# A change to a kernel

A Trainium2 kernel in raw Bass. Each change is traced through the code before it is run; then its result is given, and at the end why.

## The inputs

From the reference program:

~~~python
kernel_name = 'mk_adaln_ffn_d1_seqx_r8_2f0212'
~~~

The reference program's inputs, by name, type and shape:

~~~text
x: float32 [128, 32, 512]
itok_B_78_3631: int32 [128]
L0_cond_log_dt: float32 [32]
L0_cond_C: float32 [32, 64, 2]
L0_cond_log_A_real: float32 [32, 64]
L0_cond_A_imag: float32 [32, 64]
L0_cond_D: float32 [32]
L0_ffn_gate_w: float32 [1376, 512]
L0_ffn_up_w: float32 [1376, 512]
L0_ffn_down_w: float32 [512, 1376]
L0_ffn_gate_w_scale: float32 []
L0_ffn_up_w_scale: float32 []
L0_ffn_down_w_scale: float32 []
L0_ffn_gate_in_scale: float32 []
L0_ffn_up_in_scale: float32 []
L0_ffn_down_in_scale: float32 []
~~~

## The kernel

This version passes the check below. Parts that the changes do not touch are left out, as marked.

~~~python
from contextlib import ExitStack
import math
import numpy as np
import concourse.bass as bass
from concourse import mybir
F32 = mybir.dt.float32
F32R = mybir.dt.float32r
BF16 = mybir.dt.bfloat16
I32 = mybir.dt.int32
U16 = mybir.dt.uint16
ALU = mybir.AluOpType
ACT = mybir.ActivationFunctionType
P = 128
B, C, L = 128, 32, 512
N = 64
I = 1376
HB = 4
NBLK = C // HB
TOK = HB * B
LB = L // P
CH = -(-I // P)
TAIL = I - (CH - 1) * P
PAIRS = (CH + 1) // 2
KA, KB = 16, 32
ANGLE, DECAY, SIN, SIN_HALF = 13, 14, 3, 7
M = KB + KA
JC = C // 2
FIRST = 2
LATE = JC - FIRST
LEN0, UNIT, STEPS = M + 1, M + 1 + 4, M + 1 + 4 + KA
CONSTS = STEPS + M
PADK = P - 1
ROW = 640
SHORT = L - P
K_GROUPS = [slice(0, FIRST), slice(FIRST, 6), slice(6, JC)]
WARM = (1, 1, 8, 2)
EARLY, MIDDLE = 2 * P, 5 * P
READ = 1
EMPTY = 2
UP20 = 2.0 ** 20
HALF_CODE = 2.0 ** -60
Y_SCALE, H_SCALE = 2.0 ** -80, 2.0 ** -20
CODE = 2.0 ** -120
CODES_PER_HIGH, MIDDLE_OF_HIGH = 2.0 ** -4, 2.0 ** -5
HIGH_PER_CODE = 16.0
LOWEST = float(0x8000 + 16 * 0x7E)
TOP = 448.0
MAGIC = 1.5 * 2.0 ** 23
# ... lines 49 to 52 left out
TURN = 6.283185
PI2_1 = 6.28125
PI2_2 = 2 * math.pi - PI2_1
PI_IN = 3.1415925
SQ = 32
SQUARES = [(i, j) for j in range(TAIL // SQ) for i in range(P // SQ)]
def width(c):
    return P if c < CH - 1 else TAIL
def pair_rows(e):
    return (P, 2) if e < PAIRS - 1 else (TAIL, 1)
def adaln_ffn_kernel(nc, xT, xn, params, scales, unit, stepped, wg_d, wu_d, wd_d, out):
    kpad = nc.dram_tensor("kpad_scratch", (C, ROW), F32, kind="Internal")
    toep_d = bass.AP(kpad, 0, [[HB * ROW, NBLK], [1, P], [ROW, HB], [1, L]])
    with ExitStack() as ctx:
        def sb(name, shape, dt=F32):
            return ctx.enter_context(nc.sbuf_tensor(name, shape, dt))
        def sem(name):
            return ctx.enter_context(nc.semaphore(name))
        def bank(name):
            return ctx.enter_context(nc.psum_tensor(name, [P, 512], F32))
        gate_ps = [bank(f"gate_ps{i}") for i in range(2)]
        up_ps = [bank(f"up_ps{i}") for i in range(2)]
        down_ps = [bank(f"down_ps{i}") for i in range(2)]
        y_ps = [bank(f"y_ps{i}") for i in range(2)]
        wg = sb("wg", [P, LB, I], BF16)
        wu = sb("wu", [P, LB, I], BF16)
        wd = sb("wd", [P, CH, L], BF16)
        prm = sb("prm", [P, 6 * JC + CONSTS])
        sl = sb("sl", [P, 6 + B])
        dsk, cst = prm[:, 5 * JC:6 * JC], prm[:, 6 * JC:]
        scl, leni = sl[:, 0:6], sl[:, 6:].bitcast(I32)
        lenf = sb("lenf", [P, B])
        mask = sb("mask", [P, LB, B])
        fac = sb("fac", [P, 10])
        R_GATE, R_UP, S_GATE, S_UP, S_DOWN, R_DOWN, T_UP, D_GATE, D_UP = range(9)
        sm = sb("sm", [P, 40, JC])
        zrow = sb("zrow", [C, P])
        toep = [sb(f"toep{i}", [P, HB, L]) for i in range(2)]
# ... lines 91 to 98 left out
        sil = [sb(f"sil{i}", [P, TOK]) for i in range(2)]
        hv = [sb(f"hv{i}", [P, 2, TOK]) for i in range(3)]
        hq = [sb(f"hq{i}", [P, CH, TOK], BF16) for i in range(2)]
        by_token = sb("by_token", [P, 1, HB * TAIL], BF16)
        turned_32 = sb("turned_32", [P, HB, TAIL], BF16)
        def inside(tile, lo, *shape):
            flat = tile[:].rearrange("p a b -> p (a b)")
            flat = flat if flat.dtype == F32 else flat.bitcast(F32)
            flat = flat[:, lo:lo + math.prod(shape)]
            if len(shape) == 3:
                return flat.rearrange("p (j t m) -> p j t m", t=shape[1], m=shape[2])
            return flat.rearrange("p (j m) -> p j m", m=shape[1])
        turns, whole = inside(res[0], 0, JC, M), inside(res[0], JC * M, JC, M)
        wave = inside(res[1], 0, JC, 2, M)
        dec = inside(hq[0], 0, JC, M)
        unit_tile = inside(hq[0], JC * M, 1, P + FIRST * KB)
        one_by_one = unit_tile[:, :, 0:P]
        dsk_first = unit_tile[:, 0, P:].rearrange("p (j b) -> p j b", b=KB)
        by_step = inside(hq[0], JC * M + P + FIRST * KB, LATE, M)[0:LATE]
        decay_t = inside(hq[0], JC * M + P + FIRST * KB + LATE * M, 1, P)[0:LATE]
        gu, gv = inside(hq[1], 0, JC, 2, KA), inside(hq[1], 2 * JC * KA, JC, 2, KA)
        gk = inside(hq[1], 4 * JC * KA, JC, 2, KA)
        krow = inside(hq[1], 6 * JC * KA, C, KB)[0:KA]
        halves = [slice(0, N), slice(N, P)]
        params_in, scales_in = sem("params_in"), sem("scales_in")
        gate_in, up_in = sem("gate_in"), sem("up_in")
        middle_in, weights_in, down_in = sem("middle_in"), sem("weights_in"), sem("down_in")
        xt_in = [sem(f"xt_in{i}") for i in range(2)]
        conv_in = [sem(f"conv_in{i}") for i in range(2)]
        copied = [sem(f"copied{i}") for i in range(2)]
        added = [sem(f"added{i}") for i in range(2)]
        xlast_in = sem("xlast_in")
        chain = sem("chain")
        zeros_set, zeros_in, k_stored = sem("zeros_set"), sem("zeros_in"), [sem(f"k_stored{i}") for i in range(len(K_GROUPS))]
        toep_first = [sem(f"toep_first{m}") for m in range(2 * HB)]
        unit_in, decay_ready, dec_ready = sem("unit_in"), sem("decay_ready"), sem("dec_ready")
        turned_ready, turned_copied, dec_arg_ready = sem("turned_ready"), sem("turned_copied"), sem("dec_arg_ready")
        angle_ready, sines_ready = sem("angle_ready"), sem("sines_ready")
        turns_ready, abs_turns_ready, wave_ready = sem("turns_ready"), sem("abs_turns_ready"), sem("wave_ready")
        g_ready, scales_ready, fac_ready = sem("g_ready"), sem("scales_ready"), sem("fac_ready")
        gain_chain, norm_ready, gain_ready = sem("gain_chain"), sem("norm_ready"), sem("gain_ready")
        k_ready, k_copied = sem("k_ready"), sem("k_copied")
        k_first = sem("k_first")
        x_high, x_split = sem("x_high"), sem("x_split")
        taps_high, taps_split = sem("taps_high"), sem("taps_split")
        gate_ready, up_ready, silu_done = sem("gate_ready"), sem("up_ready"), sem("silu_done")
        prod_done, h_coded = sem("prod_done"), sem("h_coded")
        h_bounded, hq_ready = sem("h_bounded"), sem("hq_ready")
        y_ready, yv_done, y_coded = sem("y_ready"), sem("yv_done"), sem("y_coded")
        y_bounded, yq_ready = sem("y_bounded"), sem("yq_ready")
        tail_turned, tail_moved = sem("tail_turned"), sem("tail_moved")
        down_ready, out_done, last_done = sem("down_ready"), sem("out_done"), sem("last_done")
        stored = sem("stored")
        def at_least(eng, s, v):
            if not (isinstance(v, int) and v <= 0):
                eng.wait_ge(s, v)
        def splits_to(g, pair):
            return 1 if isinstance(g, int) and g == 0 else 2 * (g - 1) + pair + 1
        def k_in_bank(i, half):
            js = K_GROUPS[i]
            bank, lo = (down_ps, gate_ps, down_ps)[i][half], (0, 0, 2 * KB)[i]
            return bank[0:KA, lo:lo + (js.stop - js.start) * KB].rearrange("p (j b) -> p j b", b=KB)
        def rows_of_k(i, half):
            return krow[:].rearrange("p (j f) b -> p j f b", f=2)[:, K_GROUPS[i], half]
        def late_half(part):
            return slice(FIRST + part * LATE // 2, FIRST + (part + 1) * LATE // 2)
        def arg_in_bank(part):
            return gate_ps[part][:, 0:LATE // 2 * M].rearrange("p (j m) -> p j m", m=M)
        def high(ap):
            return ap.bitcast(U16).rearrange("p a (b s) -> p a b s", s=2)[:, :, :, 1]
        def yq_of(par, h):
            return yq[par][:, :, :, h * B:(h + 1) * B].rearrange("p v k b -> p (v k) b")
        def hq_of(par, e):
            w, k = pair_rows(e)
            return hq[par][0:w, 2 * e:2 * e + k, :]
        def last_bank(t, cols):
            return gate_ps[0] if cols.start else (down_ps[0], down_ps[1], y_ps[0], y_ps[1])[t]
        block = ctx.enter_context(nc.Block())
        @block.sync
        def _(sp):
            sp.dma_start(prm[:], params).then_inc(params_in, 16)
            sp.dma_start(sl[:], scales).then_inc(scales_in, 16)
            sp.wait_ge(zeros_set, 1)
            sp.dma_start(bass.AP(kpad, 0, [[ROW, C], [1, PADK]]), zrow[:, 0:PADK]).then_inc(zeros_in, 16)
            sp.dma_start(unit_tile[:, 0], unit).then_inc(unit_in, 16)
            sp.dma_start(by_step, stepped).then_inc(unit_in, 16)
            def load_x_t(g, par):
                sp.dma_start(xt[par][:], xT[g]).then_inc(xt_in[par], 16)
            def load_toep(g, par):
                sp.dma_start(toep[par][:], toep_d[g]).then_inc(conv_in[par], 16)
            def copy_x(g, par):
                sp.dma_start(out[:, bass.ts(g, HB), :], xn[:, bass.ts(g, HB), :]).then_inc(copied[par], 16)
            load_x_t(0, 0)
            load_x_t(1, 1)
            def store_k(b):
                lo, n = 2 * K_GROUPS[b].start, 2 * (K_GROUPS[b].stop - K_GROUPS[b].start)
                if b:
                    sp.wait_ge(k_copied, 2 * b)
                else:
                    sp.wait_ge(k_first, 2)
                sp.dma_start(bass.AP(kpad, lo * ROW + PADK, [[KB, KA], [ROW, n], [1, KB]]),
                             krow[:, lo:lo + n, :]).then_inc(k_stored[b], 16)
            store_k(0)
            sp.wait_ge(zeros_in, 16)
            sp.wait_ge(k_stored[0], 16)
            for h in range(HB):
                sp.dma_start(toep[0][:, h], toep_d[0, :, h]).then_inc(toep_first[h], 16)
            store_k(1)
            sp.wait_ge(k_stored[1], 16)
            for h in range(HB):
                sp.dma_start(toep[1][:, h], toep_d[1, :, h]).then_inc(toep_first[HB + h], 16)
            sp.wait_ge(y_ready, HB)
            load_toep(2, 0)
            load_x_t(2, 0)
            store_k(2)
            sp.wait_ge(k_stored[2], 16)
            for g in range(NBLK - 2):
                if g + 3 < NBLK:
                    sp.wait_ge(y_ready, HB * (g + 2))
                    load_x_t(g + 3, (g + 3) % 2)
                    load_toep(g + 3, (g + 3) % 2)
                if g == 0:
                    copy_x(0, 0)
                else:
                    sp.wait_ge(added[(g - 1) % 2], 16 * ((g - 1) // 2 + 1))
                copy_x(g + 1, (g + 1) % 2)
            sp.wait_ge(y_ready, HB * (NBLK - 1))
            sp.dma_start(xt[0][:], xn[:, HB * (NBLK - 1):HB * NBLK, :]).then_inc(xlast_in, 16)
            for t, part, cols in LAST_PARTS:
                sp.wait_ge(last_done, t + part + 1)
                sp.dma_start(out[:, HB * (NBLK - 1) + t, cols], xt[0][:, t, cols]).then_inc(stored, 16)
            sp.wait_ge(stored, 16 * len(LAST_PARTS))
        @block.gpsimd
        def _(pool):
            nc.gpsimd.memset(zrow[:], 0.0).then_inc(zeros_set, 1)
            pool.wait_ge(zeros_in, 16)
            pool.wait_ge(scales_in, 16)
            pool.dma_start(wg[:, :, 0:EARLY], wg_d[:, :, 0:EARLY]).then_inc(gate_in, 16)
            pool.dma_start(wu[:, :, 0:EARLY], wu_d[:, :, 0:EARLY]).then_inc(up_in, 16)
            def s(i, n=1):
                return sm[:, i:i + n, :]
            pool.wait_ge(decay_ready, 1)
            nc.gpsimd.tensor_tensor(s(27), s(9), s(9), ALU.mult).then_inc(gain_chain, 1)
            nc.gpsimd.tensor_tensor(s(31, 2), s(37, 2), s(9).broadcast_to([P, 2, JC]), ALU.mult).then_inc(gain_chain, 1)
            pool.wait_ge(gain_chain, 1)
            nc.gpsimd.tensor_tensor(s(27), s(27), s(28), ALU.add).then_inc(norm_ready, 1)
            pool.wait_ge(gain_chain, 2)
            nc.gpsimd.tensor_tensor(s(33), s(31), s(30), ALU.subtract)
            nc.gpsimd.tensor_tensor(s(34), s(29), s(32), ALU.add).then_inc(gain_ready, 1)
            pool.wait_ge(toep_first[1], 16)
            pool.dma_start(wg[:, :, EARLY:MIDDLE], wg_d[:, :, EARLY:MIDDLE]).then_inc(middle_in, 16)
            pool.dma_start(wu[:, :, EARLY:MIDDLE], wu_d[:, :, EARLY:MIDDLE]).then_inc(middle_in, 16)
            pool.dma_start(wg[:, :, MIDDLE:], wg_d[:, :, MIDDLE:]).then_inc(weights_in, 16)
            pool.dma_start(wu[:, :, MIDDLE:], wu_d[:, :, MIDDLE:]).then_inc(weights_in, 16)
            pool.wait_ge(toep_first[2 * HB - 1], 16)
            pool.dma_start(wd[:, 0:CH - 1, :],
                           wd_d[0:(CH - 1) * P, :].rearrange("(k p) n -> p k n", p=P)).then_inc(down_in, 16)
            pool.dma_start(wd[0:TAIL, CH - 1, :], wd_d[(CH - 1) * P:I, :]).then_inc(down_in, 16)
            def move_tail(g, par):
                at_least(pool, down_ready, READ + HB * (g - 1))
                pool.wait_ge(tail_turned, g + 1)
                for i, j in SQUARES:
                    to = hq[par][SQ * j:SQ * (j + 1), CH - 1, :].rearrange("p (t b) -> p t b", t=HB)
                    nc.gpsimd.tensor_copy(to[:, :, SQ * i:SQ * (i + 1)],
                                          turned_32[SQ * i:SQ * (i + 1), :, SQ * j:SQ * (j + 1)]).then_inc(tail_moved, 1)
            def add_to_x(g, par, half):
                move_tail(g, par)
                at_least(pool, out_done, EMPTY + HB * (g + 1))
                at_least(pool, copied[par], 16 * (half + 1))
                pool.dma_start(out[:, bass.ts(g, HB), :], res[par][:], accum_op=ALU.add).then_inc(added[par], 16)
            for g in range(NBLK - 1):
                add_to_x(g, g % 2, g // 2)
            pool.wait_ge(added[0], 16 * (NBLK // 2))
            pool.wait_ge(added[1], 16 * (NBLK // 2 - 1))
        @block.scalar
        def _(act):
            act.wait_ge(zeros_set, 1)
            nc.scalar.activation(sil[0][0:C, 0:1], zrow[:, 0:1], ACT.Exp)
            act.wait_ge(params_in, 16)
            act.wait_ge(decay_ready, 1)
            for j in range(FIRST):
                nc.scalar.activation(dec[:, j], cst[:, 0:M], ACT.Exp, scale=sm[:, DECAY, j:j + 1]).then_inc(dec_ready, 1)
            act.wait_ge(turned_ready, 1)
            nc.scalar.copy(decay_t[:, 0], y_ps[0][0:LATE, 0:P]).then_inc(turned_copied, 1)
            act.wait_ge(angle_ready, 1)
            nc.scalar.activation(sm[:, SIN, :], sm[:, ANGLE, :], ACT.Sin)
            nc.scalar.activation(sm[:, SIN_HALF, :], sm[:, ANGLE, :], ACT.Sin, scale=0.5).then_inc(sines_ready, 1)
            def waves(i):
                js = K_GROUPS[i]
                act.wait_ge(turns_ready, i + 1)
                nc.scalar.activation(whole[:, js], turns[:, js], ACT.Abs).then_inc(abs_turns_ready, 1)
                nc.scalar.activation(wave[:, js, 1], turns[:, js], ACT.Sin, scale=-TURN)
                act.wait_ge(abs_turns_ready, i + 1)
                nc.scalar.activation(wave[:, js, 0], whole[:, js], ACT.Sin, bias=cst[:, M:M + 1],
                                     scale=-TURN).then_inc(wave_ready, 1)
            def copy_k(i):
                for half in range(2):
                    act.wait_ge(k_ready, 2 * i + half + 1)
                    nc.scalar.copy(rows_of_k(i, half), k_in_bank(i, half)).then_inc(k_copied, 1)
            waves(0)
            for part in range(2):
                act.wait_ge(dec_arg_ready, part + 1)
                nc.scalar.activation(dec[:, late_half(part)], arg_in_bank(part), ACT.Exp).then_inc(dec_ready, 1)
            act.wait_ge(fac_ready, 1)
            nc.scalar.activation(sil[0][:, 0:1], fac[:, 0:1], ACT.Silu)
            waves(1)
            waves(2)
            copy_k(1)
            def high_x(g, par, half, pair):
                at_least(act, xt_in[par], 16 * (half + 1))
                at_least(act, y_ready, HB * (g - 1) + 2 * pair + 2)
                nc.scalar.copy(xh[pair][:], xt[par][:, 2 * pair:2 * pair + 2]).then_inc(x_high, 1)
            def high_taps(g, par, half, pair):
                at_least(act, conv_in[par], 16 * half)
                at_least(act, y_ready, HB * (g - 1) + 2 * pair + 2)
                nc.scalar.copy(th[pair][:], toep[par][:, 2 * pair:2 * pair + 2, 0:SHORT]).then_inc(taps_high, 1)
            def code_y(g, par, h):
                m = HB * g + h
                at_least(act, yv_done, m + 1)
                at_least(act, up_ready, CH * (g - 1))
                values = high(yv[h % 2][:]).rearrange("p v (k b) -> p (v k) b", k=LB)
                nc.scalar.activation(yq_of(par, h).bitcast(U16), values, ACT.Copy, bias=MIDDLE_OF_HIGH,
                                     scale=CODES_PER_HIGH).then_inc(y_coded, 1)
            def code_h(g, par, e, n):
                w, k = pair_rows(e)
                at_least(act, prod_done, n)
                if e == 0:
                    at_least(act, down_ready, READ + HB * (g - 1))
                nc.scalar.activation(hq_of(par, e).bitcast(U16), high(hv[e % 3][0:w, 0:k]), ACT.Copy,
                                     bias=MIDDLE_OF_HIGH, scale=CODES_PER_HIGH).then_inc(h_coded, 1)
            def code_tail(n):
                at_least(act, prod_done, n)
                nc.scalar.activation(by_token[:].bitcast(U16), high(hv[(PAIRS - 1) % 3][:, 0:1, 0:HB * TAIL]), ACT.Copy,
                                     bias=MIDDLE_OF_HIGH, scale=CODES_PER_HIGH).then_inc(h_coded, 1)
            def down_scaled(g, par, half, t):
                if t == 0:
                    at_least(act, copied[par], 16 * (half + 1))
                at_least(act, down_ready, READ + HB * g + t + 1)
                from_bank = y_ps[t % 2] if isinstance(g, int) and g == NBLK - 2 and t >= 2 else down_ps[t % 2]
                nc.scalar.activation(res[par][:, t, :], from_bank[:], ACT.Copy,
                                     scale=fac[:, S_DOWN:S_DOWN + 1]).then_inc(out_done, 1)
            def slots(g, par, half, first, ahead):
                splits = FIRST_SPLITS if first else SPLITS
                for c in range(CH):
                    n = CH * g + c
                    b = (par + c) % 2
                    w, cols = (P, HB * TAIL) if ahead and c == CH - 1 else (width(c), TOK)
                    at_least(act, gate_ready, n + 1)
                    at_least(act, prod_done, n - 1)
                    nc.scalar.activation(sil[b][0:w, 0:cols], gate_ps[b][0:w, 0:cols], ACT.Silu,
                                         scale=fac[0:w, S_GATE:S_GATE + 1]).then_inc(silu_done, 1)
                    if c in OUT_SLOTS[:-1] and not first:
                        down_scaled(g - 1, 1 - par, half - (1 - par), OUT_SLOTS.index(c))
                    if c == 1 and not first:
                        code_tail(n - 1)
                    if c and c % 2 == 0:
                        code_h(g, par, c // 2 - 1, n)
                    if ahead and c in CODE_PLAN:
                        code_y(g + 1, 1 - par, CODE_PLAN[c])
                    if ahead == 2 and c in splits:
                        high_x(g + 2, par, half + 1, splits[c])
                    if ahead == 2 and c - 1 in splits:
                        high_taps(g + 2, par, half + 1, splits[c - 1])
                    if c == OUT_SLOTS[-1] and not first:
                        down_scaled(g - 1, 1 - par, half - (1 - par), HB - 1)
            act.wait_ge(scales_ready, 1)
            def high_x_first(g, pair):
                act.wait_ge(xt_in[g], 16)
                at_least(act, y_ready, HB * g)
                nc.scalar.copy(xh[pair][:], xt[g][:, 2 * pair:2 * pair + 2]).then_inc(x_high, 1)
            def high_taps_first(g, pair):
                act.wait_ge(toep_first[HB * g + 2 * pair], 16)
                act.wait_ge(toep_first[HB * g + 2 * pair + 1], 16)
                nc.scalar.copy(th[pair][:], toep[g][:, 2 * pair:2 * pair + 2, 0:SHORT]).then_inc(taps_high, 1)
            high_x_first(0, 1)
            high_taps_first(0, 1)
            code_y(0, 0, 0)
            code_y(0, 0, 1)
            code_y(0, 0, 2)
            high_x_first(1, 1)
            code_y(0, 0, 3)
            high_taps_first(1, 1)
            copy_k(2)
            slots(0, 0, 0, True, 2)
            for stored_k in k_stored:
                act.wait_ge(stored_k, 16)
            for j in range((NBLK - 4) // 2):
                slots(2 * j + 1, 1, j, False, 2)
                slots(2 * j + 2, 0, j + 1, False, 2)
            slots(NBLK - 3, 1, NBLK // 2 - 2, False, 2)
            slots(NBLK - 2, 0, NBLK // 2 - 1, False, 1)
            slots(NBLK - 1, 1, NBLK // 2 - 1, False, 0)
            code_h(NBLK - 1, 1, PAIRS - 1, CH * NBLK)
        @block.tensor
        def _(pe):
            pe.wait_ge(params_in, 16)
            def unit_terms(i):
                js = K_GROUPS[i]
                for half in range(2):
                    row = slice(N * half, N * half + 1)
                    unit_row = cst[row, UNIT:UNIT + KA]
                    if i == 0:
                        nc.tensor.matmul(k_in_bank(0, half), unit_row, dsk_first[row], start=True, stop=False)
                    else:
                        nc.tensor.matmul(k_in_bank(i, half)[:, :, 0], unit_row, dsk[row, js],
                                         start=False, stop=True).then_inc(k_ready, 1)
            def k_of(i):
                js = K_GROUPS[i]
                pe.wait_ge(g_ready, i + 1)
                for j in range(js.start, js.stop):
                    for t in range(2):
                        for half, rows in enumerate(halves):
                            last = i == 0 and j == js.stop - 1 and t == 1
                            mm = nc.tensor.matmul(k_in_bank(i, half)[:, j - js.start], gk[rows, j, t],
                                                  wave[rows, j, t, 0:KB], start=(i > 0 and j == js.start and t == 0),
                                                  stop=last)
                            if last:
                                mm.then_inc(k_ready, 1)
                if i:
                    unit_terms(i)
            def warm_small(count):
                for n in range(count):
                    nc.tensor.matmul(y_ps[n % 2][:, 0:6 * JC + CONSTS], prm[:, 0:P], prm[:], start=True, stop=True)
            def warm(count):
                for n in range(count):
                    nc.tensor.matmul(y_ps[n % 2][:], wg[:, 0, 0:P], wg[:, 0:2, 0:EARLY], start=True, stop=True)
            pe.wait_ge(unit_in, 32)
            pe.wait_ge(decay_ready, 1)
            nc.tensor.matmul(y_ps[0][0:LATE, 0:P], sm[:, DECAY, FIRST:], one_by_one[:, 0], start=True,
                             stop=True).then_inc(turned_ready, 1)
            pe.wait_ge(turned_copied, 1)
            for part in range(2):
                js = slice(part * LATE // 2, (part + 1) * LATE // 2)
                nc.tensor.matmul(arg_in_bank(part), decay_t[:, 0], by_step[:, js], start=True,
                                 stop=True).then_inc(dec_arg_ready, 1)
            unit_terms(0)
            warm_small(WARM[0])
            k_of(0)
            warm_small(WARM[1])
            pe.wait_ge(gate_in, 16)
            warm(WARM[2])
            k_of(1)
            warm(WARM[3])
            def conv_whole(g, h):
                pe.wait_ge(toep_first[HB * g + h], 16)
                if h == 0:
                    pe.wait_ge(xt_in[g], 16)
                at_least(pe, yv_done, HB * g + h - 1)
                for d in (0, 1, 3, 2):
                    last = nc.tensor.matmul(y_ps[h % 2][:, d * P:L], toep[g][:, h, d * P:(d + 1) * P],
                                            xt[g][:, h, 0:L - d * P], start=(d == 0), stop=(d == 2))
                last.then_inc(y_ready, 1)
            def conv_low_taps_last(g, h):
                pair, q = h // 2, h % 2
                pe.wait_ge(x_split, splits_to(g, pair))
                pe.wait_ge(taps_high, splits_to(g, pair))
                pe.wait_ge(yv_done, HB * g + h - 1)
                for taps, xs in ((th, xh), (th, xl), (toep, xt), (tl, xh)):
                    if taps is tl:
                        pe.wait_ge(taps_split, splits_to(g, pair))
                    for d in (3,) if taps is toep else (0, 1, 2):
                        cols, rest = slice(d * P, (d + 1) * P), slice(0, L - d * P)
                        ch = (g, h) if taps is toep else (pair, q)
                        last = nc.tensor.matmul(y_ps[q][:, d * P:L], taps[ch[0]][:, ch[1], cols], xs[ch[0]][:, ch[1], rest],
                                                start=(taps is th and xs is xh and d == 0), stop=(taps is tl and d == 2))
                last.then_inc(y_ready, 1)
            def conv(g, par, h, distances):
# ... lines 466 to 471 left out
                for d in distances:
                    cols, rest = slice(d * P, (d + 1) * P), slice(0, L - d * P)
                    if d == 3:
                        nc.tensor.matmul(y_ps[q][:, 3 * P:L], toep[par][:, h, cols], xt[par][:, h, rest],
                                         start=False, stop=False)
                        continue
                    for n, (taps, xs) in enumerate(((th, xh), (th, xl), (tl, xh))):
                        last = nc.tensor.matmul(y_ps[q][:, d * P:L], taps[pair][:, q, cols], xs[pair][:, q, rest],
                                                start=(d == 0 and n == 0), stop=(d == 2 and n == 2))
                if d == 2:
                    last.then_inc(y_ready, 1)
            def down_part(g, par, c):
                for t, k in DOWN_ORDER[HB * c:HB * (c + 1)]:
# ... lines 485 to 489 left out
                    if k == 0:
                        at_least(pe, out_done, EMPTY + HB * g + t - 1)
                    mm = nc.tensor.matmul(down_ps[t % 2][:], hq[par][0:w, k, t * P:(t + 1) * P],
                                          wd[0:w, k, :], start=(k == 0), stop=(k == CH - 1))
                    if k == CH - 1:
                        mm.then_inc(down_ready, 1)
            def wide_down_part(g, par, c):
                lo = sum(WIDE_COUNTS[:c])
                for t, k in WIDE_ORDER[lo:lo + WIDE_COUNTS[c]]:
                    w = width(k)
                    if t == 0 and k == CH - 1:
# ... lines 501 to 505 left out
                    if k == 0 and t >= 2:
                        pe.wait_ge(yv_done, HB * NBLK)
                    mm = nc.tensor.matmul((y_ps if t >= 2 else down_ps)[t % 2][:], hq[par][0:w, k, t * P:(t + 1) * P],
                                          wd[0:w, k, :], start=(k == 0), stop=(k == CH - 1))
                    if k == CH - 1:
                        mm.then_inc(down_ready, 1)
            def by_channels(h, last):
                pe.wait_ge(yq_ready, last + 1)
                cols = slice(h * B, (last + 1) * B)
                for c in range(2):
                    for ps, wt, version, ready in ((gate_ps, wg, 0, gate_ready), (up_ps, wu, 1, up_ready)):
                        for k in range(LB):
                            mm = nc.tensor.matmul(ps[c][:, cols], wt[:, k, c * P:(c + 1) * P],
                                                  yq[0][:, version, k, cols], start=(k == 0), stop=(k == LB - 1))
                        if last == HB - 1:
                            mm.then_inc(ready, 1)
            def beside(g, par, c, down, ahead):
                for step, h, distances in (CONV_PLAN if down else FIRST_CONV_PLAN).get(c, ()):
                    if step <= ahead:
                        conv(g + step, (par + step) % 2, h, distances)
                if down and not ahead:
                    wide_down_part(g - 1, 1 - par, c)
                elif down:
                    down_part(g - 1, 1 - par, c)
            def tail_by_token(par, b):
                for ps, wt, version, ready in ((gate_ps, wg, 0, gate_ready), (up_ps, wu, 1, up_ready)):
                    for t in range(HB):
                        for k in range(LB):
                            mm = nc.tensor.matmul(ps[b][:, t * TAIL:(t + 1) * TAIL], yq[par][:, version, k, t * P:(t + 1) * P],
                                                  wt[:, k, (CH - 1) * P:], start=(k == 0), stop=(k == LB - 1))
                    mm.then_inc(ready, 1)
            def slots(g, par, down, ahead):
                for c in range(CH):
                    n = CH * g + c
                    b = (par + c) % 2
                    w = width(c)
                    if not (isinstance(n, int) and n < 2):
                        if c * P == MIDDLE and not down:
                            pe.wait_ge(weights_in, 32)
                        at_least(pe, silu_done, n - 1)
                        at_least(pe, prod_done, n - 1)
                        if ahead and c == CH - 1:
                            tail_by_token(par, b)
                            beside(g, par, c, down, ahead)
                            continue
                        for lo, hi in (((0, HB - 1), (HB - 1, HB)) if c == 0 else ((0, HB),)):
                            if c == 0 and hi == HB:
                                beside(g, par, c, down, ahead)
                            if c == 0:
                                at_least(pe, yq_ready, HB * g + hi)
                            cols = slice(lo * B, hi * B)
                            for ps, wt, version, ready in ((gate_ps, wg, 0, gate_ready), (up_ps, wu, 1, up_ready)):
                                for k in range(LB):
                                    mm = nc.tensor.matmul(ps[b][0:w, cols], wt[:, k, c * P:c * P + w],
                                                          yq[par][:, version, k, cols], start=(k == 0), stop=(k == LB - 1))
                                if hi == HB:
                                    mm.then_inc(ready, 1)
                    if c or not down:
                        beside(g, par, c, down, ahead)
            conv_whole(0, 0)
            conv_whole(0, 1)
            conv_low_taps_last(0, 2)
            conv_low_taps_last(0, 3)
            k_of(2)
            pe.wait_ge(k_copied, 2)
            pe.wait_ge(up_in, 16)
            by_channels(0, 1)
            conv_whole(1, 0)
            conv_whole(1, 1)
            by_channels(2, 3)
            pe.wait_ge(middle_in, 32)
            slots(0, 0, False, 2)
            pe.wait_ge(k_copied, 2 * (len(K_GROUPS) - 1))
            pe.wait_ge(down_in, 32)
            with pe.Fori(0, (NBLK - 4) // 2) as j:
                slots(2 * j + 1, 1, True, 2)
                slots(2 * j + 2, 0, True, 2)
            slots(NBLK - 3, 1, True, 2)
            slots(NBLK - 2, 0, True, 1)
            slots(NBLK - 1, 1, True, 0)
            full = slice(0, L)
            for t, chunks, cols in ((0, range(6), full), (1, range(6), full), (0, range(6, 8), full), (1, range(6, 8), full),
                                    (2, range(6), full), (0, range(8, CH), full), (1, range(8, CH), full),
                                    (2, range(6, CH), full), (3, range(CH), slice(0, 3 * P)),
                                    (3, range(CH), slice(3 * P, L))):
                for k in chunks:
                    w = width(k)
                    if t == 0:
                        pe.wait_ge(hq_ready, PAIRS * (NBLK - 1) + k // 2 + 1)
                    if k == 0:
                        pe.wait_ge(out_done, EMPTY + HB * (NBLK - 2) + t + 1)
                    mm = nc.tensor.matmul(last_bank(t, cols)[:, cols], hq[1][0:w, k, t * P:(t + 1) * P],
                                          wd[0:w, k, cols], start=(k == 0), stop=(k == CH - 1))
                    if k == CH - 1:
                        mm.then_inc(down_ready, 1)
        @block.vector
        def _(dve):
            v = nc.vector
            done = [0]
            def did(ins):
                done[0] += 1
                ins.then_inc(chain, 1)
                return done[0]
            def after(tag):
                dve.wait_ge(chain, tag)
            def link(ins):
                after(did(ins))
            def s(i, n=1):
                return sm[:, i:i + n, :]
            def f(i):
                return fac[:, i:i + 1]
            def sc(i):
                return scl[:, i:i + 1]
            v.memset(fac[:], 0.0).then_inc(out_done, EMPTY)
            dve.wait_ge(params_in, 16)
            pr = prm[:, 0:5 * JC].rearrange("p (f h) -> p f h", f=5)
            ai, cc = pr[:, 2:3, :], pr[:, 3:5, :]
            dt, ar, decay = s(8), s(9), s(DECAY)
# ... lines 624 to 628 left out
            def both(ap):
                return ap.broadcast_to([P, 2, JC])
            ex, ek, er, eq, two_k = pr[:, 0:2, :], s(0, 2), s(2, 2), s(4, 2), s(6, 2)
            e = did(v.tensor_scalar(ex, ex, -87.0, 88.0, ALU.max, ALU.min))
# ... lines 633 to 673 left out
            after(a)
            a = did(v.tensor_scalar(s(17), s(15), float(KB), None, ALU.mult))
            dve.wait_ge(decay_ready, 1)
            b = did(v.tensor_scalar(x, decay, -87.0, None, ALU.max))
            def in_steps(ap):
                return ap.rearrange("p j (t m) -> p j t m", m=KA)
            def tau_by_j(js):
                return r[:, :, js].rearrange("p t (j o) -> p j t o", o=1).broadcast_to([P, js.stop - js.start, 3, KA])
            def steps(js):
                table = cst[:, STEPS:CONSTS].rearrange("p (o t m) -> p o t m", o=1, m=KA)
                return table.broadcast_to([P, js.stop - js.start, 3, KA])
            def decayed(i):
                js = K_GROUPS[i]
                n = js.stop - js.start
                dve.wait_ge(wave_ready, i + 1)
                dve.wait_ge(dec_ready, FIRST if i == 0 else FIRST + 2)
                return did(v.tensor_tensor(wave[:, js], wave[:, js],
                                           dec[:, js].rearrange("p j (t m) -> p j t m", t=1).broadcast_to([P, n, 2, M]),
                                           ALU.mult))
# ... lines 693 to 755 left out
            def pair_by_j(ap, js, m):
                n = js.stop - js.start
                return ap[:, :, js].rearrange("p (o t) j -> p j t o", t=1).broadcast_to([P, n, 2, m])
            def g_of(i):
                js = K_GROUPS[i]
                w = damped[i]
                after(a)
                after(w)
                v.tensor_tensor(gu[:, js], wave[:, js, :, KB:], pair_by_j(s(38), js, KA), ALU.mult)
                w = did(v.tensor_tensor(gv[:, js], wave[:, js, :, KB:], pair_by_j(s(39), js, KA), ALU.mult))
                after(w)
                v.tensor_tensor(gk[:, js, 0], gu[:, js, 0], gv[:, js, 1], ALU.add)
                v.tensor_tensor(gk[:, js, 1], gv[:, js, 0], gu[:, js, 1], ALU.subtract).then_inc(g_ready, 1)
            g_of(0)
            js = K_GROUPS[1]
# ... lines 771 to 773 left out
            w = did(v.tensor_scalar(whole[:, js], turns[:, js], MAGIC, MAGIC, ALU.add, ALU.subtract))
            for half in range(2):
                dve.wait_ge(k_ready, half + 1)
                v.tensor_copy(rows_of_k(0, half), k_in_bank(0, half)).then_inc(k_first, 1)
            after(w)
            v.tensor_tensor(turns[:, js], turns[:, js], whole[:, js], ALU.subtract).then_inc(turns_ready, 1)
            js = K_GROUPS[2]
            w = did(v.tensor_tensor(in_steps(turns[:, js]), tau_by_j(js), steps(js), ALU.mult))
            after(last)
            v.tensor_scalar(mask[:, 0, :], lenf[:], cst[:, LEN0:LEN0 + 1], HALF_CODE, ALU.is_gt, ALU.mult)
            after(w)
            w = did(v.tensor_scalar(whole[:, js], turns[:, js], MAGIC, MAGIC, ALU.add, ALU.subtract))
            v.tensor_scalar(mask[:, 1, :], lenf[:], cst[:, LEN0 + 1:LEN0 + 2], HALF_CODE, ALU.is_gt, ALU.mult)
            after(w)
            v.tensor_tensor(turns[:, js], turns[:, js], whole[:, js], ALU.subtract).then_inc(turns_ready, 1)
            damped.append(decayed(1))
            g_of(1)
            v.tensor_scalar(mask[:, 2, :], lenf[:], cst[:, LEN0 + 2:LEN0 + 3], HALF_CODE, ALU.is_gt, ALU.mult)
            v.tensor_scalar(mask[:, 3, :], lenf[:], cst[:, LEN0 + 3:LEN0 + 4], HALF_CODE, ALU.is_gt, ALU.mult).then_inc(scales_ready, 1)
            damped.append(decayed(2))
            g_of(2)
            dve.wait_ge(scales_ready, 1)
            masked = mask[:].rearrange("p k b -> p (k b)")
            def low_x(g, pair):
                at_least(dve, x_high, splits_to(g, pair))
                v.tensor_tensor(xl[pair][:], xt[g % 2][:, 2 * pair:2 * pair + 2], xh[pair][:].bitcast(F32),
                                ALU.subtract).then_inc(x_split, 1)
            def low_taps(g, pair):
                at_least(dve, taps_high, splits_to(g, pair))
                v.tensor_tensor(tl[pair][:], toep[g % 2][:, 2 * pair:2 * pair + 2, 0:SHORT], th[pair][:].bitcast(F32),
                                ALU.subtract).then_inc(taps_split, 1)
            def scale_y(g, h):
                m = HB * g + h
                q = h % 2
                at_least(dve, y_ready, m + 1)
                at_least(dve, y_coded, m - 1)
                v.scalar_tensor_tensor(yv[q][:, 0, :], y_ps[q][:], f(D_GATE), masked, ALU.mult, ALU.mult)
                v.scalar_tensor_tensor(yv[q][:, 1, :], y_ps[q][:], f(D_UP), masked, ALU.mult,
                                       ALU.mult).then_inc(yv_done, 1)
            def bound_y(g, par, h):
                at_least(dve, y_coded, HB * g + h + 1)
                codes = yq_of(par, h).bitcast(U16)
                v.tensor_scalar(codes, codes, HIGH_PER_CODE, LOWEST, ALU.mult, ALU.min).then_inc(y_bounded, 1)
            def finish_y(g, par, h):
                at_least(dve, y_bounded, HB * g + h + 1)
                v.tensor_scalar(yq_of(par, h), yq_of(par, h), Y_SCALE / CODE, TOP * Y_SCALE, ALU.mult,
                                ALU.min).then_inc(yq_ready, 1)
            def product(n, m, par, c, by_tokens):
                b = (par + c) % 2
                w, cols = (P, HB * TAIL) if by_tokens else (width(c), TOK)
                at_least(dve, silu_done, n + 1)
                at_least(dve, up_ready, n + 1)
                if c % 2 == 0:
                    at_least(dve, h_coded, m - 2)
                v.scalar_tensor_tensor(hv[c // 2 % 3][0:w, c % 2, 0:cols], sil[b][0:w, 0:cols], fac[0:w, S_UP:S_UP + 1],
                                       up_ps[b][0:w, 0:cols], ALU.mult, ALU.mult).then_inc(prod_done, 1)
            def bound_h(m, par, e):
                at_least(dve, h_coded, m + 1)
                codes = hq_of(par, e).bitcast(U16)
                v.tensor_scalar(codes, codes, HIGH_PER_CODE, LOWEST, ALU.mult, ALU.min).then_inc(h_bounded, 1)
            def finish_h(m, par, e):
                at_least(dve, h_bounded, m + 1)
                v.tensor_scalar(hq_of(par, e), hq_of(par, e), H_SCALE / CODE, TOP * H_SCALE, ALU.mult,
                                ALU.min).then_inc(hq_ready, 1)
            def bound_tail(g):
                at_least(dve, h_coded, PAIRS * (g + 1))
                codes = by_token[:].bitcast(U16)
                v.tensor_scalar(codes, codes, HIGH_PER_CODE, LOWEST, ALU.mult, ALU.min).then_inc(h_bounded, 1)
            def finish_tail(g):
                at_least(dve, h_bounded, PAIRS * (g + 1))
                v.tensor_scalar(by_token[:], by_token[:], H_SCALE / CODE, TOP * H_SCALE, ALU.mult,
                                ALU.min).then_inc(hq_ready, 1)
            def turn_tail(g):
                at_least(dve, hq_ready, PAIRS * (g + 1))
                at_least(dve, tail_moved, len(SQUARES) * g)
                v.transpose(turned_32[:].rearrange("p t i -> p (t i)"), by_token[:, 0]).then_inc(tail_turned, 1)
            def residual(t, ps, part, cols):
                if t == 0:
                    dve.wait_ge(xlast_in, 16)
                dve.wait_ge(down_ready, READ + HB * (NBLK - 1) + t + part + 1)
                v.scalar_tensor_tensor(xt[0][:, t, cols], ps[:, cols], f(S_DOWN), xt[0][:, t, cols],
                                       ALU.mult, ALU.add).then_inc(last_done, 1)
            def slots(g, par, ahead, first):
                splits = FIRST_SPLITS if first else SPLITS
                for c in range(CH):
                    n = CH * g + c
                    m = PAIRS * g + c // 2
                    product(n, m, par, c, ahead and c == CH - 1)
                    if c == 1 and not first:
                        bound_tail(g - 1)
                        finish_tail(g - 1)
                    if ahead and c in SCALE_PLAN:
                        scale_y(g + 1, SCALE_PLAN[c])
                    if c and c % 2 == 0:
                        bound_h(m - 1, par, c // 2 - 1)
                    if ahead and c in FINISH_PLAN:
                        bound_y(g + 1, 1 - par, FINISH_PLAN[c])
                    if c == 1 and not first:
                        turn_tail(g - 1)
                    if c and c % 2 == 0:
                        finish_h(m - 1, par, c // 2 - 1)
                    if ahead and c in FINISH_PLAN:
                        finish_y(g + 1, 1 - par, FINISH_PLAN[c])
                    if ahead == 2 and c - 1 in splits:
                        low_x(g + 2, splits[c - 1])
                    if ahead == 2 and c - 2 in splits:
                        low_taps(g + 2, splits[c - 2])
                    if c == CH - 1 and ahead == 2:
                        scale_y(g + 2, 0)
# ... lines 883 to 898 left out
            low_taps(1, 1)
            dve.wait_ge(k_ready, 2 * len(K_GROUPS))
            slots(0, 0, 2, True)
            for g in range(1, NBLK - 2):
# ... lines 903 to 910 left out
CONV_PLAN = {
# ... lines 912 to 915 left out
FIRST_CONV_PLAN = {**CONV_PLAN, 0: [], 1: [(1, 2, [0, 1, 3])], 2: [(1, 2, [2])], 3: [(1, 3, [0])]}
SCALE_PLAN = {0: 1, 3: 2, 5: 3}
CODE_PLAN = {0: 0, 1: 1, 4: 2, 6: 3}
FINISH_PLAN = {1: 0, 2: 1, 5: 2, 7: 3}
SPLITS, FIRST_SPLITS = {2: 0, 7: 1}, {3: 0, 7: 1}
OUT_SLOTS = [5, 7, 9, 10]
DOWN_ORDER = [(t, k) for tiles, chunks in (((0, 1), range(6)), ((0, 1), range(6, CH)), ((2, 3), range(CH)))
              for t in tiles for k in chunks]
WIDE_ORDER = [(t, k) for chunks in (range(6), range(6, CH)) for t in range(HB) for k in chunks]
WIDE_COUNTS = [4, 8, 6, 6, 5, 4, 4, 3, 2, 2, 0]
LAST_PARTS = [(0, 0, slice(0, L)), (1, 0, slice(0, L)), (2, 0, slice(0, L)),
              (HB - 1, 0, slice(0, 3 * P)), (HB - 1, 1, slice(3 * P, L))]
def trig_constants():
    t = np.zeros((P, CONSTS), np.float32)
    t[:, 0:KB] = np.arange(KB)
    t[:, KB:M] = KB * np.arange(KA)
    t[:, M] = math.pi / 2
    t[:, LEN0:UNIT] = np.arange(P)[:, None] + P * np.arange(LB)[None, :]
    t[:, STEPS:] = np.concatenate([np.arange(KB), np.arange(KA)]) / (2 * math.pi)
    t[0, UNIT] = t[N, UNIT] = 1.0
    return t
def kernel(**inputs):
# ... lines 938 to 943 left out
    def by_channel(z):
        return z.reshape(JC, 2, N).transpose(1, 2, 0).reshape(P, JC)
# ... lines 946 to 957 left out
    def by_k(w):
        return w.T.reshape(LB, P, I).transpose(1, 0, 2)
# ... lines 960 to 965 left out
    args = [nc.dram_tensor(k, z.shape, mybir.dt.from_np(z.dtype), kind="ExternalInput").ap() for k, z in arrays.items()]
    args.append(nc.dram_tensor("out", (B, C, L), F32, kind="ExternalOutput").ap())
# ... lines 968 to 971 left out
~~~

## The check

Each version is built for the chip and then run in the instruction-level simulator with its race detector on. The run must end, and the outputs must be finite and agree with the reference within bounds. A version can fail by a data race, a semaphore race, a deadlock, NaN or inf, wrong values, a read of memory that it has not written, or a refusal by the build. The simulator fills memory that was never written with NaN and refuses most reads of bytes that still belong to an earlier tile. The race detector takes semaphore waits and drains, with what follows from them, as order. Queue order serves between TensorE's matmuls and transposes, except in the row-tile case below; on another engine it does not order a compute instruction's write after an earlier compute instruction's read, whatever the distance. It also counts as data races, when nothing orders them, two engines on one PSUM bank and 32-partition quadrant, reads included; two matmuls from different row tiles of one tiling mode into one bank and quadrant; and two Pool instructions in which different Q7 cores both read or both write the same 16 partitions, the cores being counted from each operand's start partition. A wait on an engine's compute instruction covers its earlier compute instructions. Most reads of SBUF or PSUM bytes last written under another tensor's name are refused, padding included.

## Change 1, to the kernel above

~~~diff
--- before.py
+++ after.py
@@ -120,6 +120,8 @@
         gk = inside(hq[1], 4 * JC * KA, JC, 2, KA)
         krow = inside(hq[1], 6 * JC * KA, C, KB)[0:KA]
         halves = [slice(0, N), slice(N, P)]
+        last_group = [slice(6, 11), slice(11, JC)]
+        wave_by_half = [inside(hv[i], 0, 5 * 2 * 2, KB) for i in range(2)]
         params_in, scales_in = sem("params_in"), sem("scales_in")
         gate_in, up_in = sem("gate_in"), sem("up_in")
         middle_in, weights_in, down_in = sem("middle_in"), sem("weights_in"), sem("down_in")
@@ -139,6 +141,7 @@
         gain_chain, norm_ready, gain_ready = sem("gain_chain"), sem("norm_ready"), sem("gain_ready")
         k_ready, k_copied = sem("k_ready"), sem("k_copied")
         k_first = sem("k_first")
+        halves_zero, halves_set = sem("halves_zero"), sem("halves_set")
         x_high, x_split = sem("x_high"), sem("x_split")
         taps_high, taps_split = sem("taps_high"), sem("taps_split")
         gate_ready, up_ready, silu_done = sem("gate_ready"), sem("up_ready"), sem("silu_done")
@@ -156,10 +159,12 @@
             return 1 if isinstance(g, int) and g == 0 else 2 * (g - 1) + pair + 1
         def k_in_bank(i, half):
             js = K_GROUPS[i]
-            bank, lo = (down_ps, gate_ps, down_ps)[i][half], (0, 0, 2 * KB)[i]
+            bank, lo = (down_ps, gate_ps)[i][half], 0
             return bank[0:KA, lo:lo + (js.stop - js.start) * KB].rearrange("p (j b) -> p j b", b=KB)
         def rows_of_k(i, half):
             return krow[:].rearrange("p (j f) b -> p j f b", f=2)[:, K_GROUPS[i], half]
+        def last_k_in_bank(part):
+            return down_ps[part][0:KA, 2 * KB:2 * KB + 5 * 2 * KB].rearrange("p (j f b) -> p j f b", f=2, b=KB)
         def late_half(part):
             return slice(FIRST + part * LATE // 2, FIRST + (part + 1) * LATE // 2)
         def arg_in_bank(part):
@@ -231,6 +236,8 @@
         @block.gpsimd
         def _(pool):
             nc.gpsimd.memset(zrow[:], 0.0).then_inc(zeros_set, 1)
+            for part in range(2):
+                nc.gpsimd.memset(wave_by_half[part], 0.0).then_inc(halves_zero, 1)
             pool.wait_ge(zeros_in, 16)
             pool.wait_ge(scales_in, 16)
             pool.dma_start(wg[:, :, 0:EARLY], wg_d[:, :, 0:EARLY]).then_inc(gate_in, 16)
@@ -250,6 +257,12 @@
             pool.dma_start(wu[:, :, EARLY:MIDDLE], wu_d[:, :, EARLY:MIDDLE]).then_inc(middle_in, 16)
             pool.dma_start(wg[:, :, MIDDLE:], wg_d[:, :, MIDDLE:]).then_inc(weights_in, 16)
             pool.dma_start(wu[:, :, MIDDLE:], wu_d[:, :, MIDDLE:]).then_inc(weights_in, 16)
+            pool.wait_ge(halves_zero, 2)
+            pool.wait_ge(g_ready, 3)
+            for part, js in enumerate(last_group):
+                for half, rows in enumerate(halves):
+                    to = wave_by_half[part][rows].rearrange("p (j t f) b -> p (j t) f b", t=2, f=2)[:, :, half]
+                    nc.gpsimd.tensor_copy(to, wave[rows, js, :, 0:KB].rearrange("p j t b -> p (j t) b")).then_inc(halves_set, 1)
             pool.wait_ge(toep_first[2 * HB - 1], 16)
             pool.dma_start(wd[:, 0:CH - 1, :],
                            wd_d[0:(CH - 1) * P, :].rearrange("(k p) n -> p k n", p=P)).then_inc(down_in, 16)
@@ -291,6 +304,11 @@
                 act.wait_ge(abs_turns_ready, i + 1)
                 nc.scalar.activation(wave[:, js, 0], whole[:, js], ACT.Sin, bias=cst[:, M:M + 1],
                                      scale=-TURN).then_inc(wave_ready, 1)
+            def copy_last_k():
+                for part, js in enumerate(last_group):
+                    act.wait_ge(k_ready, 4 + part + 1)
+                    to = krow[:].rearrange("p (j f) b -> p j f b", f=2)[:, js]
+                    nc.scalar.copy(to, last_k_in_bank(part)).then_inc(k_copied, 1)
             def copy_k(i):
                 for half in range(2):
                     act.wait_ge(k_ready, 2 * i + half + 1)
@@ -378,7 +396,7 @@
             high_x_first(1, 1)
             code_y(0, 0, 3)
             high_taps_first(1, 1)
-            copy_k(2)
+            copy_last_k()
             slots(0, 0, 0, True, 2)
             for stored_k in k_stored:
                 act.wait_ge(stored_k, 16)
@@ -402,6 +420,20 @@
                     else:
                         nc.tensor.matmul(k_in_bank(i, half)[:, :, 0], unit_row, dsk[row, js],
                                          start=False, stop=True).then_inc(k_ready, 1)
+            def last_k():
+                pe.wait_ge(g_ready, 3)
+                for part, js in enumerate(last_group):
+                    pe.wait_ge(halves_set, 2 * part + 2)
+                    for j in range(js.start, js.stop):
+                        for t in range(2):
+                            n = 2 * (2 * (j - js.start) + t)
+                            nc.tensor.matmul(last_k_in_bank(part)[:, j - js.start], gk[:, j, t],
+                                             wave_by_half[part][:, n:n + 2], start=(j == js.start and t == 0), stop=False)
+                    for half in range(2):
+                        row = slice(N * half, N * half + 1)
+                        mm = nc.tensor.matmul(last_k_in_bank(part)[:, :, half, 0], cst[row, UNIT:UNIT + KA], dsk[row, js],
+                                              start=False, stop=(half == 1))
+                    mm.then_inc(k_ready, 1)
             def k_of(i):
                 js = K_GROUPS[i]
                 pe.wait_ge(g_ready, i + 1)
@@ -566,7 +598,7 @@
             conv_whole(0, 1)
             conv_low_taps_last(0, 2)
             conv_low_taps_last(0, 3)
-            k_of(2)
+            last_k()
             pe.wait_ge(k_copied, 2)
             pe.wait_ge(up_in, 16)
             by_channels(0, 1)
~~~

### Trace

1. Hunks in order.
 - New views: `last_group` is channels-pairs 6..10 and 11..15; `wave_by_half[i]` is an F32 view over `hv[0]`, `hv[1]`, shape [128, 20, 32].
 - Semaphores `halves_zero`, `halves_set`.
 - `k_in_bank` loses its third group; `last_k_in_bank(part)` is `down_ps[part]`, partitions 0..15, columns 64..383.
 - Pool: two memsets of `wave_by_half`, later four copies from `wave` (in `res[1]`), incrementing `halves_set`.
 - Scalar: `copy_last_k` replaces `copy_k(2)`; it reads `down_ps[part]` and writes `krow` in `hq[1]`.
 - Tensor: `last_k` replaces `k_of(2)`. It reads `gk`, `wave_by_half`, `cst` and `dsk`, writes `down_ps[part]` and increments `k_ready`.

2. Do the views fit? `hv` tiles hold 2·512 = 1024 floats per partition, and the view takes 20·32 = 640. The bank view takes 64 + 5·2·32 = 384 of 512 columns. Both fit, and no space is added.

3. Is the index arithmetic right? Row index in `wave_by_half` is (j·2+t)·2+f. For j=6, t=0: n=0, rows 0 and 1. For j=8, t=1: n=2·(4+1)=10. For j=10, t=1: n=2·(8+1)=18, rows 18 and 19, the last. The copy target `"p (j t f) b -> p (j t) f b"` at `[:, :, half]` is [64, 10, 32]. The source `wave[rows, js, :, 0:KB]` is [64, 5, 2, 32] with steps 96 and 48, so (j t) merges to step 48. Shapes agree. Rows 0..63 fill only f=0, rows 64..127 only f=1, and the rest stays zero from the memset. A 128-row contraction therefore gives each half's sum in its own 32 columns, and `krow`'s (j f) order matches. Values are as intended.

4. Accumulation bits: `start=(j == js.start and t == 0)` clears the bank's quadrant 0. Later j columns find clear bits and overwrite, and t=1 adds. The unit terms then add at b=0. Could the clearing hurt group 0, which sat in columns 0..63 of the same bank? Its data was read by DVE before `k_first`, and `pe.wait_ge(g_ready, 3)` follows those copies in DVE order. Nothing is lost, and no DVE read overlaps.

5. Semaphore counts. `k_ready`: `k_of(0)` gives 2, `unit_terms(1)` gives 2, `last_k` gives one per part, total 6. `copy_last_k` waits 5 and 6; DVE waits `2 * len(K_GROUPS)` = 6. `k_copied`: `copy_k(1)` 2, `copy_last_k` 2, total 4, which `store_k(2)` and the tensor wait of 4 expect. `halves_set` waits are 2 and 4 against four increments from one engine. All are consistent.

6. Deadlock? Pool waits `g_ready` 3 before loading `wd`. `g_of(2)` needs `wave_ready` 3 and `dec_ready`, both from Scalar work that does not need `wd`. The wg/wu loads stand ahead of the new wait. Tensor needs `down_in` only after `slots(0, ...)`. No cycle appears in the printed lines.

7. Pool cores. The copy with rows 64..127 starts at partition 64, so counted cores 0..3 write what cores 4..7 zeroed. `pool.wait_ge(halves_zero, 2)` closes that. Against the gain arithmetic reading `sm` over 128 partitions, `g_ready` 3 comes after the gains, as far as the printed lines show (DVE's use of `gain_ready` is in left-out lines). Against `move_tail`, `tail_turned` follows DVE's `k_ready` 6, which follows `halves_set` 4. These are ordered.

8. Is `wave` final when Pool reads it, and `hv` free afterwards? `decayed(2)` is waited on by `after(w)` before `g_of(2)` increments `g_ready`. The first `product` writing `hv[0]` stands behind DVE's wait for `k_ready` 6, which covers the tensor reads. Closed.

9. Now the tensor instructions by row tile. The main products use `gk[:, j, t]`, all 128 rows, so they have a single row position. The unit terms differ: `row = slice(N * half, N * half + 1)`, so half 0 contracts one row at partition 0 and half 1 one row at partition 64. By the Trainium skill's TensorE page, the tile's row position follows the operands' start partition. These are thus two small matmuls of equal shape, one tiling mode, on different row tiles (0 and 64).

10. Where do they write? For part 0 both go to `last_k_in_bank(0)[:, :, half, 0]`, namely `down_ps[0]`, partitions 0..15. Half 0 takes columns 64, 128, ..., 320 and half 1 columns 96, 160, ..., 352. The columns are disjoint, yet bank and quadrant are the same. In the version before, `k_in_bank(i, half)` chose `(down_ps, gate_ps, down_ps)[i][half]`, a separate bank for each half, so row 0 and row 64 never met in one bank.

11. Does anything order the pair? The loop `for half in range(2)` issues them back to back, with no wait between and no increment on the first. Only queue order remains. The Trainium skill's PSUM page says different row tiles may not access one bank at the same time, that software must synchronise them, and that such writes in one bank and quadrant raise a collision even at disjoint columns. The check likewise excepts row tiles from queue order. The question stays open in the code, and the pair is a PSUM conflict. It recurs for part 1 in `down_ps[1]`.

12. Could the full-height matmul before them help? It stands before half 0, not between the halves. The final `mm.then_inc(k_ready, 1)` comes after both and orders only the reader.

13. Weighing: layout, counts, Pool cores and the reuse of `hv` close. The one fault is the pair of unit-term matmuls from row tiles 0 and 64 into the same bank and quadrant of `down_ps[part]`. It is present on every schedule, as the two are adjacent on the queue with no wait. The forecast is a data race reported as a PSUM conflict between tensor instructions.

Verdict before the run: it fails with a data race (chance of passing: 8 in 100).

### Result

The version failed with a data race.

~~~text
PsumBankConflict: PSUM bank conflict (core 0): PE WRITE(down_ps0) and the earlier PE WRITE(down_ps0) both use PSUM bank 4, partitions 0-31, and nothing orders them: the earlier instruction is PE instruction #82 and engine PE is only synchronized with PE instructions through #51. PSUM collision: two Tensor Engine matmuls from different row tiles (stationary operands at SBUF partitions 0 and 64, tiling mode 32x32) write the same PSUM bank quadrant (partitions 0-15 and 0-15) without ordering. The PE array runs different row tiles of one tiling mode concurrently; on trn2 this is NRT error 1004 (PSUM_COLLISION) at 4 or more fp32 columns per matmul and silently wrong sums at 1-2 columns.
Prior Instruction I-1020 :  PE Matmult out=[dt.float32@down_ps0_set+64:[[512, 16], [64, 5]]] in=[dt.float32@prm_set+86:[[213, 1], [1, 5]], dt.float32@prm_set+149:[[213, 1], [1, 16]]] start_tensor_calc=False stop_tensor_calc=False tile_size=(32, 32) tile_position=(0, 0) 
Current Instruction I-1021 :  PE Matmult out=[dt.float32@down_ps0_set+96:[[512, 16], [64, 5]]] in=[dt.float32@prm_set+13718:[[213, 1], [1, 5]], dt.float32@prm_set+13781:[[213, 1], [1, 16]]] start_tensor_calc=False stop_tensor_calc=True tile_size=(32, 32) tile_position=(64, 0)  update:S[k_ready]++1
~~~

## Trying a fix

Steps 9 to 11 found this fault. PE #82 (I-1020) is half 0 at tile_position (0, 0), I-1021 is half 1 at (64, 0). Both write down_ps0, bank 4, partitions 0-15, while PE is synchronized only through #51. A completion wait between the halves is missing, in either part.

~~~diff
--- before.py
+++ after.py
@@ -143,4 +143,5 @@
         k_first = sem("k_first")
         halves_zero, halves_set = sem("halves_zero"), sem("halves_set")
+        unit_row_done = sem("unit_row_done")
         x_high, x_split = sem("x_high"), sem("x_split")
         taps_high, taps_split = sem("taps_high"), sem("taps_split")
@@ -432,6 +433,10 @@
                     for half in range(2):
                         row = slice(N * half, N * half + 1)
+                        if half:
+                            pe.wait_ge(unit_row_done, part + 1)
                         mm = nc.tensor.matmul(last_k_in_bank(part)[:, :, half, 0], cst[row, UNIT:UNIT + KA], dsk[row, js],
                                               start=False, stop=(half == 1))
+                        if half == 0:
+                            mm.then_inc(unit_row_done, 1)
                     mm.then_inc(k_ready, 1)
             def k_of(i):
~~~

Half 0 now signals its own completion, and half 1 waits for count 1 in part 0 and 2 in part 1. The second increment follows the first wait, so the count cannot race, and the waited matmul is already issued, so nothing deadlocks. Between parts the bank changes, and group 0's small matmuls lie behind `g_ready` 3. The remaining risk is a hidden fault around the Pool copies, whose order against the gains rests partly on left-out lines. Chance of passing: 87 in 100.

The patched version passed the check.

The pass confirms that waiting between the two halves ends the conflict; the patched version was not run on a chip. The patch cures the fault: `unit_row_done` counts the completion of half 0 before half 1 is issued. The layout, the Pool copies and the merged banks all stay. Given up is the back-to-back issue of the halves, with nothing placed between them. The wait for count 2 in part 1 was not tested alone.

## Why change 1 failed

The deciding rule stands in the check, the message and the PSUM page of the Trainium skill: queue order does not serve between different row tiles of one tiling mode in one bank and quadrant. Before the change, `k_in_bank(i, half)` gave each half its own bank, so the missing wait did no harm.

A chip would be harmed too: the page measured error 1004 at 4 or more fp32 columns, and here there are 5.

The trace in hindsight. The forecast before the run was right, and steps 9 to 11 decided it.

Step 11 over-reads the PSUM page with "even at disjoint columns": the page says this of two different engines. For row tiles it names bank and quadrant, with error 1004 at 4 or more fp32 columns per matmul and silently wrong sums at 1 or 2. The message reports the conflict at disjoint columns, with starts +64 and +96.

The recurrence in `down_ps[1]` follows from the code but was not reported, as the run stopped at part 0; the patched version guards it with `unit_row_done` 2. The ordering of the gain arithmetic in step 7 rested partly on left-out lines.

To carry over. When outputs that had a PSUM bank each are merged into one bank, check the start partitions of the operands of every small matmul into it: two from different row tiles of one tiling mode that write the same 32-partition quadrant of the bank must be ordered by a semaphore wait or a drain, even at disjoint columns.
